# A change to a kernel

A Trainium2 kernel in raw Bass. Each change is traced through the code before it is run; then its result is given, and at the end why.

## The inputs

The reference program's inputs, by name, type and shape:

~~~text
x: float32 [64, 32, 512]
ctx_768: float32 [64, 257, 384]
L0_xattn_Wq: float32 [512, 1024]
L0_xattn_Wk: float32 [384, 1024]
L0_xattn_Wv: float32 [384, 1024]
L0_xattn_Wo: float32 [1024, 512]
L0_xattn_bo: float32 [512]
L0_attn_Wq: float32 [512, 1024]
L0_attn_Wk: float32 [512, 1024]
L0_attn_Wv: float32 [512, 1024]
L0_attn_Wo: float32 [1024, 512]
L0_attn_rel_bias_emb: float32 [32, 16]
L0_ffn_clip_x: float32 [1]
L0_ffn_clip_down: float32 [1]
L0_ffn_w_gate: float32 [1408, 512]
L0_ffn_w_up: float32 [1408, 512]
L0_ffn_w_down: float32 [512, 1408]
~~~

## The kernel

This version passes the check below. Parts that the changes do not touch are left out, as marked.

~~~python
from contextlib import ExitStack
import concourse.bass as bass
import numpy as np
from concourse import mybir
ALU = mybir.AluOpType
ACT = mybir.ActivationFunctionType
F32 = mybir.dt.float32
F32R = mybir.dt.float32r
BF16 = mybir.dt.bfloat16
I32 = mybir.dt.int32
AX_X = mybir.AxisListType.X
P = 128
EPS = 1e-5
RSQRT_SEED = 0x5F3759DF
ROUND = 1.5 * 2.0 ** 23
# ... lines 16 to 18 left out
        self.nc, self.at, self.end, self.where = nc, at, nc.sbuf_usable_end, {}
    def __call__(self, name, shape, dtype):
        size = int(np.prod(shape[1:])) * mybir.dt.size(dtype)
        self.where[name] = self.at
# ... lines 23 to 70 left out
    half, exact = BUCKETS // 2, BUCKETS // 4
# ... lines 72 to 117 left out
def gate_up_units(last=False):
# ... lines 119 to 131 left out
def build_kernel(nc, x, ctx_768, Wq, Wk, Wv, Wo, bo, a_Wq, a_Wk, a_Wv, a_Wo, rel_emb, clip_x, clip_down,
                 w_gate, w_up, w_down, out):
    NB, SQ, D = x.shape
    SK, DC = ctx_768.shape[1:]
    INNER = Wq.shape[1]
    HEADS, DH = 16, 64
    assert INNER == HEADS * DH and SQ == 32 and SK == 2 * P + 1
    TOK = NB * SQ
    TILES = TOK // P
    KD, KC, KI = D // P, DC // P, INNER // P
    SKP = SK + 1
    QSCALE = 1.0 / 8.0
    HID = w_gate.shape[0]
    FC = HID // P
    NCH = TOK // 512
# ... lines 147 to 149 left out
    out_rows = out.rearrange("b s d -> (b s) d")
    x1_dram = out_rows
    ctx = ExitStack()
    with ctx:
        def sem(name):
            return ctx.enter_context(nc.semaphore(name))
# ... lines 156 to 161 left out
        sb = Places(nc, base)
# ... lines 163 to 172 left out
        tiny = sb("tiny", [P, 16], F32)
        clips = sb("clips", [P, 2], F32)
        xmax = sb("xmax", [P, TILES], F32)
        PHASES = sb.at
        GROUP = 4
# ... lines 178 to 182 left out
        MIXED = sb.at
# ... lines 184 to 193 left out
        early = Places(nc, MIXED)
        wq = early("wq", [P, 2, KD, INNER], F32R)
        xnT = early("xnT", [P, 2, KD, GROUP, P], F32R)
        assert early.at <= HEADWORK
        wkT = early("wkT", [P, 2, KI, DC], F32R)
        qT = early("qT", [P, 2, KI, GROUP, P], F32R)
        STAGED = early.at
        assert sb.at <= STAGED
        staged = early("staged", [P, 4, GROUP, 2, HB], F32)
        x_in = early("x_in", [P, GROUP, D], F32)
        x_nrm4 = early("x_nrm4", [P, GROUP, D], F32)
        wk_raw = nc.alloc_sbuf_tensor_at("wk_raw", [P, KC, INNER], F32, offset=STAGED)
        rem_rows = nc.alloc_sbuf_tensor_at("rem_rows", [NB, DC], F32, offset=STAGED + KC * INNER * 4)
        sb = Places(nc, STAGED)
        wv = sb("wv", [P, KC, INNER], F32)
        wo_raw = nc.alloc_sbuf_tensor_at("wo_raw", [P, KI, D], F32, offset=sb.at)
        wo_low = sb("wo_low", [P, KI, D], F32R)
        wo_high = sb("wo_high", [P, KI, D], F32R)
        aT_low = sb("aT_low", [P, KI, P], F32R)
        aT_high = sb("aT_high", [P, KI, P], F32R)
        assert sb.at >= early.where["x_in"]
# ... lines 215 to 217 left out
        assert sb.at >= early.where["x_nrm4"]
        sb.at = max(sb.at, early.at)
# ... lines 220 to 226 left out
        c_raw1 = nc.alloc_sbuf_tensor_at("c_raw1", [P, 2, DC], F32, offset=X_BUFS)
# ... lines 228 to 230 left out
        sb = Places(nc, PHASES)
        KPB = P // BUCKETS
        w2_raw, w2_low, w2_high = {}, {}, {}
        def low_part(name, shape):
            w2_raw[name] = nc.alloc_sbuf_tensor_at(f"w2{name}_raw", shape, F32, offset=sb.at)
# ... lines 236 to 239 left out
        x_in2 = sb("x_in2", [P, GROUP, D], F32)
        high_part("q", [P, KD, INNER])
        for name, shape in (("k", [P, KD, INNER]), ("v", [P, KD, INNER]), ("o", [P, KI, D])):
# ... lines 243 to 249 left out
        spare = Places(nc, sb.where["v2_1"])
        w_stage = nc.alloc_sbuf_tensor_at("w_stage", [P, 2, D], F32, offset=spare.at)
        wd_stage = spare("wd_stage", [P, HID], F32)
        w_nat = nc.alloc_sbuf_tensor_at("w_nat", [P, 2, D], BF16, offset=spare.at)
        wd_nat = spare("wd_nat", [P, HID], BF16)
        w_turned = spare("w_turned", [P, FC, P], BF16)
        aT2 = sb("aT2", [P, 2, KI, P], F32R)
        assert spare.at <= sb.at
        bias = sb("bias", [P, HEADS, SQ], F32)
        x_res2 = sb("x_res2", [P, D], F32)
        assert sb.at == CT0_AT
        xnT2 = sb("xnT2", [P, 2, KD, GROUP, P], F32R)
        mx2 = sb("mx2", [P, GROUP, HEADS], F32)
        sum2 = sb("sum2", [P, HEADS], F32)
# ... lines 264 to 269 stand in the diff
        emb = nc.alloc_sbuf_tensor_at("emb", [P, KPB * HEADS], F32, offset=CT1_AT + P * SQ // KPB * 4)
        xn3_dram = nc.dram_tensor("normed_for_ffn", [GROUPS - 1, P, GROUP * D], F32, kind="Internal").ap()
        wd_dram = nc.dram_tensor("down_turned", [KD, P, HID], BF16, kind="Internal").ap()
        wgu_dram = nc.dram_tensor("gate_up_turned", [FC, P, 2 * KD * P], BF16, kind="Internal").ap()
        x2_all = nc.alloc_sbuf_tensor_at("x2_all", [P, TILES, D], F32, offset=PHASES)
        sb = Places(nc, PHASES)
        xn3_all = sb("xn3_all", [P, TILES, D], F32)
        wguT = sb("wguT", [P, FC, 2, KD, P], BF16)
        wdT = sb("wdT", [P, KD, FC, P], BF16)
        h_all = sb("h_all", [P, NCH, FC, 512], F32)
        xqT = sb("xqT", [P, KD, TOK], BF16)
        hq = [sb(f"hq{i}", [P, FC, 512], BF16) for i in range(2)]
        row = sb("row", [P, D], F32)
        gu_scale = sb("gu_scale", [P, 2 * FC], F32)
        hmax = sb("hmax", [P, NCH, FC], F32)
        sd_wide = sb("sd_wide", [P, KD, P], F32)
        assert sb.at <= CT0_AT + 2 * WIDE * KD * 4 and KD == NCH
        spare = Places(nc, sb.where["hq0"])
        x_stage = spare("x_stage", [P, 4, D], F32)
        xq_nat = spare("xq_nat", [P, 4, D], BF16)
# ... lines 290 to 298 stand in the diff
        s_wq = [sem(f"wq{h}_loaded") for h in range(2)]
        s_wvo = sem("wv_wo_bo_loaded")
        s_xres = sem("x_res_loaded")
        s_ctx = [sem(f"ctx{i}_loaded") for i in range(2)]
        s_out = sem("out_stored")
        s_const = sem("constants_ready")
        s_id16 = sem("bf16_identity_ready")
# ... lines 306 to 312 left out
        s_x2 = sem("x2_loaded")
# ... lines 314 to 317 left out
        s_blocks = sem("blocks_zeroed")
        s_pd = sem("probs_in_blocks")
        s_x3 = sem("x_normed_for_ffn")
        s_raw = sem("gate_up_rows_loaded")
        s_wclamp = sem("gate_up_clamped")
        s_wround = sem("gate_up_rounded")
        s_down_raw = sem("down_rows_loaded")
# ... lines 325 to 331 stand in the diff
        s_seen = sem("bank_seen")
        s_clip = sem("clips_loaded")
        s_step3 = sem("vector_step_ffn")
        s_sig = sem("clip_exponentials")
        s_amax = sem("own_max_ready")
# ... lines 337 to 343 stand in the diff
        s_xp = sem("x_group_normed")
        s_lnp = sem("group_norm_step")
        s_wqhi = sem("wq_high_ready")
        s_wqlo = sem("wq_low_ready")
        s_staged = [sem(f"qk_slot{i}_stored") for i in range(4)]
        s_qraw = sem("qk_tile_loaded")
        s_qhi = sem("qk_high_ready")
# ... lines 351 to 357 left out
        s_ln2 = sem("output_norm_step")
# ... lines 359 to 370 left out
        class Stage:
# ... lines 372 to 378 left out
            def __call__(self, unit, t=0, section="first"):
                places, _, _ = self.sections[section]
                b, n = places[unit]
                return b, self.before(b, t, section, n)
            def before(self, b, t, section, n=0):
                _, per, at = self.sections[section]
                return per[b] * t + (at[b] + n)
        PLAN1 = [("project", project_units(), 0, 1), ("first", cross_units("first"), 0, 1),
                 ("loop", cross_units("loop"), 1, TILES - 2), ("last", cross_units("last"), TILES - 1, 1),
# ... lines 388 to 391 left out
        CHUNKS = (3, 4, 4, 4)
        assert sum(CHUNKS) == FC + KD
# ... lines 394 to 396 left out
        U3 = Stage(U2.end, [("first", x_units() + [(("ROW",), "t0")], 0, 1),
                            ("loop", gate_up_units(), 0, NCH - 1),
                            ("last", gate_up_units(last=True), NCH - 1, 1),
                            ("down", down_units(), 0, 1)])
# ... lines 401 to 406 left out
        def full(eng, place):
            b, n = place
            eng.wait_ge(filled[b], n + 1)
            return bank[b], drained[b]
        def taken(eng, place):
            b, n = place
            eng.wait_ge(drained[b], n + 2)
# ... lines 414 to 602 left out
        def act_high(act, place, out, in_):
            ps, _ = full(act, place)
            nc.scalar.activation(out, in_(ps), ACT.Copy).then_inc(copied[place[0]], 1)
# ... lines 606 to 615 left out
        def act_group_qk(act, s, j):
            wait_slot(act, s, j)
            for c in range(KC):
                ps, free = full(act, project(("QK", s, j, c, 0)))
                nc.scalar.activation(staged[:, j % 4, :, 0, c * P:(c + 1) * P], tokens_of(ps), ACT.Copy).then_inc(free, 1)
        def act_wq_high(act, h):
            half = slice(512 * h, 512 * h + 512)
            act.wait_ge(s_wq[h], 16)
            nc.scalar.activation(wq[:, 0, :, half], wq_raw[:, :, half], ACT.Copy, scale=QSCALE).then_inc(s_wqhi, 1)
# ... lines 625 to 630 left out
        def act_qk_high(act, t, rg):
            act.wait_ge(s_qraw, 16 * t + 16)
            nc.scalar.activation(qk[:, 0, rg, :, :, :].rearrange("p c b (h q) -> p h (c b) q", h=4),
                                 raw[:, :, rg, :].rearrange("p h (a q) -> p h a q", q=SQ), ACT.Copy).then_inc(s_qhi, 1)
        def act_last_key(act, b, batch):
            later = remT[:, :, :, b:]
            one = later[:, :, :, batch:batch + 1] if isinstance(batch, int) else later[:, :, :, bass.ds(batch, 1)]
            nc.scalar.activation(cT[b % 2][:, :, :, 2 * P:SK], one, ACT.Copy).then_inc(s_key, 1)
        def act_last_scalars(act, b, batch):
            later = rem_sum[:, :, b:]
            one = later[:, :, batch:batch + 1] if isinstance(batch, int) else later[:, :, bass.ds(batch, 1)]
            nc.scalar.activation(c_last[:, b % 2, :].rearrange("p (c a) -> p c a", a=1), one, ACT.Copy).then_inc(s_last, 1)
# ... lines 643 to 667 left out
        def act_wo_high(act, h):
            act.wait_ge(s_wvo, 48)
            nc.scalar.activation(wo_high[:, 4 * h:4 * h + 4, :], wo_raw[:, 4 * h:4 * h + 4, :], ACT.Copy).then_inc(s_wohi, 1)
        def act_probs_last(act, t, b, section):
# ... lines 672 to 675 left out
            ps, free = full(act, U1(("PL", b), t, section))
            nc.scalar.activation(p_last[:], ps[:], ACT.Copy).then_inc(free, 1)
# ... lines 678 to 681 left out
        def act_cross_tile(act, t, section):
            begun, more = section != "first", section != "last"
            def exp(b, rg):
                bk, _ = U1(("S", b, rg), t, section)
# ... lines 686 to 688 left out
            def scale(b, rg):
                act.wait_ge(s_rden, 16 * t + (4 * b + rg + 1))
                nc.scalar.activation(probs[b % 2][:, rg, 0:SK], probs[b % 2][:, rg, 0:SK], ACT.Copy,
                                     scale=rden[:, rg:rg + 1]).then_inc(s_scaled, 1)
# ... lines 693 to 741 left out
        def dve_low(dve, place, split, out, high, in_):
            bk, _ = place
# ... lines 744 to 747 left out
        class Chain:
            def __init__(self, dve, done, counter=s_dve):
                self.dve, self.done, self.n, self.counter = dve, done, 0, counter
            def step(self, ins):
                ins.then_inc(self.counter, 1)
                self.n += 1
            def link(self, ins):
                self.step(ins)
                self.dve.wait_ge(self.counter, self.done + self.n)
# ... lines 757 to 763 left out
        def rsqrt_of(ch, stats, ln, tiles):
# ... lines 765 to 767 left out
            mean, spread, var, half, r, y = (ln[:, i, tiles] for i in range(6))
# ... lines 769 to 785 left out
        def dve_group_norm(dve, s, x, out):
            for i in range(GROUP):
                nc.vector.tensor_scalar(out[:, i, :], x[:, i, :], group_ln[:, 0, i:i + 1], group_ln[:, 4, i:i + 1],
                                        ALU.subtract, ALU.mult).then_inc(s_xp, 1)
# ... lines 790 to 795 left out
        def dve_group_qk(dve, s, j):
            wait_slot(dve, s, j)
            for c in range(KC):
                ps, free = full(dve, project(("QK", s, j, c, 1)))
                nc.vector.tensor_copy(staged[:, j % 4, :, 1, c * P:(c + 1) * P], tokens_of(ps)).then_inc(free, 1)
        def dve_wq_low(dve, h):
            half = slice(512 * h, 512 * h + 512)
            dve.wait_ge(s_wqhi, h + 1)
            nc.vector.scalar_tensor_tensor(wq[:, 1, :, half], wq_raw[:, :, half], QSCALE, wq[:, 0, :, half].bitcast(F32),
                                           ALU.mult, ALU.subtract).then_inc(s_wqlo, 1)
# ... lines 806 to 811 left out
        def dve_qk_low(dve, t, rg, section=None):
# ... lines 813 to 866 left out
        def dve_attended(dve, t, b, m, section):
# ... lines 868 to 870 left out
            ps, free = full(dve, U1(("PV", b, m), t, section))
            nc.vector.scalar_tensor_tensor(oT[:, m, :, (b - 1) % 4, :], p_last[:].rearrange("p (s q) -> p s q", q=SQ),
                                           c_last[:, (b - 1) % 2, m:m + 1], ps[:].rearrange("p (s q) -> p s q", q=SQ),
                                           ALU.mult, ALU.add).then_inc(free, 1)
        def dve_x_out(dve, t, section):
            ps, free = full(dve, U1(("WO",), t, section))
            dve.wait_ge(s_xb, t)
            dve.wait_ge(s_out, 16 * t)
            nc.vector.tensor_tensor(x_out[:], ps[:], x_res[:], ALU.add).then_inc(free, 1)
        def dve_cross_tile(dve, t, section):
            begun, more = section != "first", section != "last"
            def row_max(b, rg):
                ps, _ = full(dve, U1(("S", b, rg), t, section))
# ... lines 884 to 887 left out
            def norm(b, rg):
                dve.wait_ge(s_rden, 16 * t + (4 * b + rg + 1))
                nc.vector.tensor_scalar(probs[b % 2][:, rg, 0:SK], probs[b % 2][:, rg, 0:SK], rden[:, rg:rg + 1], None,
                                        ALU.mult).then_inc(s_normed, 1)
# ... lines 892 to 894 left out
            for b in range(4):
# ... lines 896 to 898 left out
                if section == "first" and b == 0:
                    nc.vector.memset(cT[1][:, :, :, SK:SKP].bitcast(F32), 0.0)
                    nc.vector.tensor_tensor(rem_sum[:], remT[:, 0, :, :].bitcast(F32), remT[:, 1, :, :].bitcast(F32),
                                            ALU.add).then_inc(s_remsum, 1)
# ... lines 903 to 959 left out
        def pool_split(pool, t, b, section):
# ... lines 961 to 970 left out
            G = nc.gpsimd
            G.tensor_tensor(flat(c_nat[i][:, 0, :, :]), flat(c_raw[i][:]), zero[:].to_broadcast([P, 2 * DC]),
                            ALU.add).then_inc(s_chi, 1)
# ... lines 974 to 976 left out
        def pool_bias(pool, t):
            pool.wait_ge(s_xres, 16 * t)
            nc.gpsimd.tensor_tensor(x_res[:], x_res[:], bo_all[:], ALU.add).then_inc(s_xb, 1)
# ... lines 980 to 994 left out
        def sp_project_all(sp):
# ... lines 996 to 1029 left out
            sp.dma_start(bo_all[:], bo.rearrange("(a n) -> a n", a=1).to_broadcast([P, D])).then_inc(s_wvo, 16)
            sp.dma_start(x_res[:], rows(x_rows, 0)).then_inc(s_xres, 16)
        def sp_cross_tile(sp, t, section):
# ... lines 1033 to 1049 left out
            if begun:
                sp_x1(sp, t, section)
                sp.dma_start(x_res[:], rows(x_rows, t)).then_inc(s_xres, 16)
# ... lines 1053 to 1059 left out
        def rows(ap, t, ahead=0):
            later = ap[ahead * P:, :]
            return later[t * P:(t + 1) * P, :] if isinstance(t, int) else later[bass.ds(t * P, P), :]
# ... lines 1063 to 1189 left out
        def act_copy(act, place, out):
            ps, free = full(act, place)
            nc.scalar.activation(out, ps[:], ACT.Copy).then_inc(free, 1)
# ... lines 1193 to 1207 left out
        def act_round_weights(act, c):
# ... lines 1209 to 1213 left out
            if c < FC:
                act.wait_ge(s_wclamp, 2 * c + 2)
                nc.scalar.activation(w_nat[:], w_stage[:], ACT.Copy, bias=-ROUND).then_inc(s_wround, 1)
            else:
                act.wait_ge(s_dclamp, c - FC + 1)
                nc.scalar.activation(wd_nat[:], wd_stage[:], ACT.Copy, bias=-ROUND).then_inc(s_wround, 1)
# ... lines 1220 to 1222 left out
        def act_weight(act, name):
            act.wait_ge(s_w2[name], 16)
            for raw_, high in zip(halves(w2_raw[name]), halves(w2_high[name])):
                nc.scalar.activation(high, raw_, ACT.Copy).then_inc(s_whigh, 1)
        def act_self_all(act):
            ps, free = full(act, own(("BIAS",)))
            nc.scalar.activation(bias[:].rearrange("p h k -> p k h"), ps[:].rearrange("p (k h) -> p k h", h=HEADS),
                                 ACT.Copy).then_inc(free, 1)
# ... lines 1231 to 1268 left out
        def dve_self_scores(dve, s, j):
            if (s, j) == (0, 0):
                taken(dve, own(("BIAS",)))
            for par in range(2):
                head = 2 * j + par
                ps, free = full(dve, own(("SC", s, j, par)))
                nc.vector.tensor_tensor(pr2[:, :, head, :], ps[:, 0:GROUP * SQ].rearrange("p (t k) -> p t k", k=SQ),
                                        bias[:, head:head + 1, :].to_broadcast([P, GROUP, SQ]), ALU.add).then_inc(free, 1)
        def dve_self_max(dve, s, i, ch):
            V = nc.vector
            if i == 0:
                for par in range(2):
                    taken(dve, own(("SC", s, 7, par)))
            ch.link(V.tensor_reduce(mx2[:, i, :], pr2[:, i, :, :], AX_X, ALU.max))
# ... lines 1283 to 1285 left out
        def dve_self_probs(dve, s, i, ch):
            V = nc.vector
            dve.wait_ge(s_exp, GROUP * s + i + 1)
            ch.link(V.tensor_reduce(sum2[:], pr2[:, i, :, :], AX_X, ALU.add))
            ch.link(V.reciprocal(sum2[:], sum2[:]))
            ch.link(V.tensor_tensor(pr2[:, i, :, :], pr2[:, i, :, :],
                                    sum2[:].rearrange("p (h a) -> p h a", a=1).to_broadcast([P, HEADS, SQ]), ALU.mult))
            if s + i == 0:
                dve.wait_ge(s_blocks, 2)
            else:
                for n in range(2):
                    full(dve, own(("A2",) + ((s, i - 1) if i else (s - 1, 3)) + (n,)))
            for b in range(4):
                r = slice(SQ * b, SQ * b + SQ)
# ... lines 1300 to 1304 left out
        def dve_self_out(dve, s, i, ch2):
            V = nc.vector
            t = GROUP * s + i
            ps, free = full(dve, own(("WO2", s, i)))
            dve.wait_ge(s_xres, 16 * t + 16 * (TILES + 1))
            if t == 0:
                dve.wait_ge(s_out, 16 * (TILES + 1))
            if s and i == 0:
                dve.wait_ge(s_x3st, 16 * s)
            V.tensor_tensor(x_out4[:, i, :], ps[:], x_res2[:], ALU.add).then_inc(free, 1)
            taken(dve, own(("WO2", s, i)))
            ch2.step(V.bn_stats(out_stats[:, i, :], x_out4[:, i, :]))
# ... lines 1317 to 1322 stand in the diff
            for i in range(tiles.start, tiles.stop):
                t = GROUP * s + i
                dst = xn3_all[:, t, :] if last else x_out4[:, i, :]
                if not last:
                    dve.wait_ge(s_out, 16 * t + 16 * (TILES + 2))
                V.tensor_scalar(dst, x_out4[:, i, :], out_ln[:, 0, i:i + 1], out_ln[:, 4, i:i + 1], ALU.subtract,
                                ALU.mult).then_inc(s_x3, 1)
            for i in range(tiles.start, tiles.stop):
                t = GROUP * s + i
                dst = xn3_all[:, t, :] if last else x_out4[:, i, :]
                dve.wait_ge(s_x3, t + 1)
                ch2.step(V.tensor_reduce(xmax[:, t:t + 1], dst, AX_X, ALU.max, apply_absolute_value=True))
        def clamp(data, inverse, out, link):
            V = nc.vector
            link(V.tensor_scalar(data, data, inverse, 127.0, ALU.mult, ALU.min))
            return V.tensor_scalar(out, data, -128.0, ROUND, ALU.max, ALU.add)
        def clamp_rounded(data):
            return nc.vector.tensor_scalar(data, data, ROUND + 127.0, ROUND - 128.0, ALU.min, ALU.max)
        def dve_gate_up_weights(dve, c, ch):
            V = nc.vector
            if c >= FC:
                n = c - FC
                dve.wait_ge(s_down_raw, 16 * n + 16)
                ch.link(V.tensor_reduce(wrow[:, 0:1], wd_stage[:], AX_X, ALU.max, apply_absolute_value=True))
                ch.link(V.tensor_scalar(wrow[:, 2:3], wrow[:, 0:1], 1.0 / 127.0, None, ALU.mult))
                ch.step(V.tensor_scalar(down_scale[:, n:n + 1], wrow[:, 2:3], 1.0, None, ALU.mult))
                ch.link(V.reciprocal(wrow[:, 4:5], wrow[:, 2:3]))
                clamp(wd_stage[:], wrow[:, 4:5], wd_stage[:], ch.link).then_inc(s_dclamp, 1)
                return
            dve.wait_ge(s_raw, 32 * c + 32)
            ch.link(V.tensor_reduce(wrow[:, 0:2], w_stage[:], AX_X, ALU.max, apply_absolute_value=True))
            ch.link(V.tensor_scalar(wrow[:, 2:4], wrow[:, 0:2], 1.0 / 127.0, None, ALU.mult))
            ch.step(V.tensor_scalar(gu_wscale[:, :, c:c + 1], wrow[:, 2:4].rearrange("p (w a) -> p w a", a=1), 1.0,
                                    None, ALU.mult))
            ch.link(V.reciprocal(wrow[:, 4:6], wrow[:, 2:4]))
            for w in range(2):
                clamp(w_stage[:, w, :], wrow[:, 4 + w:5 + w], w_stage[:, w, :], ch.link).then_inc(s_wclamp, 1)
        def bf16_blocks(ps, width):
            return ps[:].bitcast(BF16)[:, 0:width].rearrange("p (k n) -> p k n", n=P)
        def dve_turned(dve, c):
            if c:
                dve.wait_ge(s_wgu, 16 * c)
            units = [("GUT", c)] if c < FC else [("DT", c - FC, part) for part in range(2)]
            for part, unit in enumerate(units):
                ps, free = full(dve, own(unit))
                k = FC - 8 if part else 8
                nc.vector.tensor_scalar(w_turned[:, 8 * part:8 * part + k, :], bf16_blocks(ps, 2 * D)[:, 0:k, :], 1.0, None,
                                        ALU.mult).then_inc(free, 1)
# ... lines 1371 to 1375 left out
        def dve_self_all(dve):
            ch, ch2 = Chain(dve, 0, s_dve), Chain(dve, 0, s_ln2)
            for s in range(GROUPS):
                more = s < GROUPS - 1
                for j in range(8):
                    if j:
                        dve_self_scores(dve, s, j - 1)
                    if j == 0 and s:
                        dve_out_rsqrt(dve, slice(0, GROUP), ch2)
                        dve_out_norm(dve, s - 1, slice(0, GROUP), ch2)
# ... lines 1386 to 1410 left out
                dve_self_out(dve, s, 0, ch2)
                dve_self_attended(dve, s, 1)
                dve_self_probs(dve, s, 2, ch)
                dve_self_out(dve, s, 1, ch2)
                if not more:
                    dve_out_rsqrt(dve, slice(0, 2), ch2)
                dve_self_attended(dve, s, 2)
                if more:
                    dve_self_x(dve, s + 1)
                dve_self_probs(dve, s, 3, ch)
                dve_self_out(dve, s, 2, ch2)
                dve_self_attended(dve, s, 3)
                if not more:
                    dve_out_norm(dve, s, slice(0, 2), ch2)
# ... lines 1425 to 1431 stand in the diff
            sp.dma_start(x_in2[:], x1_dram[s * WIDE:(s + 1) * WIDE, :].rearrange("(t p) d -> p t d", p=P)).then_inc(s_xin, 16)
        def load_chunk(sp, c):
            if c >= FC:
                sp.dma_start(wd_stage[:], rows(w_down, c - FC)).then_inc(s_down_raw, 16)
                return
            for w, src in enumerate((w_gate, w_up)):
                sp.dma_start(w_stage[:, w, :], rows(src, c)).then_inc(s_raw, 16)
        def store_turned(sp, c):
            if c < FC:
                taken(sp, own(("GUT", c)))
                sp.dma_start(wgu_dram[c], w_turned[:, 0:2 * KD, :].rearrange("p k n -> p (k n)")).then_inc(s_wgu, 16)
            else:
                for part in range(2):
                    taken(sp, own(("DT", c - FC, part)))
                sp.dma_start(wd_dram[c - FC], w_turned[:].rearrange("p k n -> p (k n)")).then_inc(s_wgu, 16)
        def sp_self_all(sp):
            load_chunk(sp, 0)
            full(sp, own(("BIAS",)))
            load_w2(sp, "v")
            load_w2(sp, "o")
            for s in range(GROUPS):
                more = s < GROUPS - 1
                if more:
                    for i in range(GROUP):
                        full(sp, own(("XT", s, i)))
                    sp.wait_ge(s_out, 16 * (GROUP * (s + 2) + 1))
                    load_x1_group(sp, s + 1)
                sp.dma_start(x_res2[:], rows(x1_dram, GROUP * s)).then_inc(s_xres, 16)
                if s:
                    sp.wait_ge(s_x3, GROUP * s)
                    sp.wait_ge(s_ln2, (GROUP + 18 + GROUP) * s)
                    sp.dma_start(xn3_dram[s - 1], x_out4[:].rearrange("p t d -> p (t d)")).then_inc(s_x3st, 16)
                first = sum(CHUNKS[:s])
                for c in range(first, first + CHUNKS[s]):
                    if c + 1 < first + CHUNKS[s]:
# ... lines 1467 to 1469 left out
                for i in range(GROUP):
                    t = GROUP * s + i
                    taken(sp, own(("WO2", s, i)))
                    sp.dma_start(rows(x1_dram, t), x_out4[:, i, :]).then_inc(s_out, 16)
                    if i < GROUP - 1:
                        sp.dma_start(x_res2[:], rows(x1_dram, t + 1)).then_inc(s_xres, 16)
                    if not more and i == 0:
                        sp.wait_ge(s_wgu, 16 * (FC + KD))
                        sp.dma_start(wdT[:].rearrange("p c k n -> p c (k n)"), wd_dram.rearrange("c p n -> p c n")).then_inc(s_wguback, 16)
                        sp.dma_start(wguT[:].rearrange("p c w k n -> p c (w k n)"), wgu_dram.rearrange("c p n -> p c n")).then_inc(s_wguback, 16)
                        sp.wait_ge(s_x3st, 16 * (GROUPS - 1))
                        sp.dma_start(xn3_all[:, 0:GROUP * (GROUPS - 1), :].rearrange("p (s t) d -> p s (t d)", t=GROUP),
# ... lines 1482 to 1488 stand in the diff
            pe.wait_ge(s_xround, 2 * turn + (half + 1))
            ps, done = empty(pe, U3(("XQ", half), n, section))
            for k in range(KD):
                for t in range(2):
                    m = pe.transpose(bf16_blocks(ps, 2 * D)[:, 2 * k + t, :], xq_nat[:, 2 * half + t, k * P:(k + 1) * P],
                                     ident16[:])
            m.then_inc(done, 1)
        def pe_gate_up(pe, n, section):
            for b in ("q0", "q1"):
                pe.wait_ge(drained[b], U3.before(b, n, section, 1))
            for i in range(FC):
                for w in range(2):
                    ps, done = empty(pe, U3(("GU"[w], i), n, section))
                    for k in range(KD):
# ... lines 1503 to 1510 stand in the diff
            for c in range(KD):
                m = pe.matmul(ps[:, c * P:(c + 1) * P], sd_wide[:, c, :], ident[:], start=True, stop=True)
            m.then_inc(done, 1)
            pe.wait_ge(s_wguback, 32)
            for half in range(2):
                pe_x(pe, half, 0, "first", 0)
            with pe.Fori(0, NCH - 1) as n:
                pe_gate_up(pe, n, "loop")
            pe_gate_up(pe, NCH - 1, "last")
            for n in range(NCH):
                banks = [empty(pe, U3(("DN", n, m), 0, "down")) for m in range(4)]
# ... lines 1522 to 1538 stand in the diff
            later = xn3_all[:, 2 * half:, :]
            act.wait_ge(s_xround, 2 * turn + (half - 1))
            act.sem_inc(s_seen, 1)
# ... lines 1542 to 1548 stand in the diff
            ps, free = full(act, U3(("XQ", half), n, section))
            act.sem_inc(s_seen, 1)
            first_token = turn * 512
            later = xqT[:, :, 256 * half:]
            dst = later[:, :, 0:256] if isinstance(turn, int) else later[:, :, bass.ds(first_token, 256)]
            nc.scalar.activation(dst, bf16_blocks(ps, 2 * D).rearrange("p (k t) n -> p k (t n)", t=2),
                                 ACT.Copy).then_inc(free, 1)
        def act_gate_up(act, n, section):
            for i in range(FC):
                empty(act, U3(("U", i), n, section))
# ... lines 1559 to 1600 stand in the diff
                return h_all[:, bass.ds(n, 1), i:i + 1, :].rearrange("p a b n -> p (a b n)")
            def h_max(i, count=2):
                taken(dve, U3(("U", i), n, section))
                first = i + 1 - count
                return V.tensor_reduce(hmax[:, bass.ds(n, 1), first:i + 1],
                                       h_all[:, bass.ds(n, 1), first:i + 1, :], AX_X, ALU.max, apply_absolute_value=True)
            for i in range(FC):
                taken(dve, U3(("G", i), n, section))
# ... lines 1609 to 1622 stand in the diff
            ch = Chain(dve, 0, s_step3)
            V.tensor_reduce(tiny[:, 4:5], xmax[:], AX_X, ALU.max).then_inc(s_amax, 1)
            V.tensor_copy(sd_wide[:], down_scale[:].rearrange("p (c a) -> p c a", a=1).to_broadcast([P, KD, P])).then_inc(s_wide, 1)
            dve.wait_ge(s_sig, 1)
            ch.link(V.tensor_scalar(tiny[:, 2:4], tiny[:, 0:2], 1.0, None, ALU.add))
            ch.link(V.reciprocal(tiny[:, 2:4], tiny[:, 2:4]))
            dve.wait_ge(s_amax_all, 1)
# ... lines 1630 to 1637 stand in the diff
            assert ch.n == BEFORE_LOOP3
            with dve.Fori(0, NCH - 1) as n:
                dve_gate_up(dve, n, "loop")
            dve_gate_up(dve, NCH - 1, "last")
            ch = Chain(dve, BEFORE_LOOP3, s_step3)
            dve.wait_ge(s_hmax, NCH)
            V.tensor_reduce(tiny[:, 8:9], hmax[:].rearrange("p a b -> p (a b)"), AX_X, ALU.max).then_inc(s_amax, 1)
# ... lines 1645 to 1696 stand in the diff
            sp_project_all(sp)
            sp_cross_tile(sp, 0, "first")
            with sp.Fori(1, TILES - 1) as t:
                sp_cross_tile(sp, t, "loop")
            sp_cross_tile(sp, TILES - 1, "last")
            sp.wait_ge(s_blocks, 1)
            for i in range(KPB):
                sp.dma_start(emb[BUCKETS * i:BUCKETS * (i + 1), HEADS * i:HEADS * (i + 1)], rel_emb).then_inc(s_emb, 16)
# ... lines 1705 to 1708 left out
        def _(pool):
            G = nc.gpsimd
            G.memset(ident[:], 0.0).then_inc(s_pool, 1)
            G.memset(zero[:], 0.0).then_inc(s_const, 1)
            pool.wait_ge(s_pool, 1)
            G.affine_select(out=ident[:], in_=ident[:], compare_op=ALU.not_equal, fill=1.0, base=0,
                            pattern=[[-1, P]], channel_multiplier=1).then_inc(s_const, 1)
            pool.wait_ge(s_const, 2)
            pool_cross_tile(pool, 0, "first")
            with pool.Fori(1, TILES - 1) as t:
                pool_cross_tile(pool, t, "loop")
            pool_cross_tile(pool, TILES - 1, "last")
            full(pool, U1(("S", 3, 3), TILES - 1, "last"))
            G.memset(emb[:], 0.0).then_inc(s_blocks, 1)
            pool_bias(pool, TILES)
            full(pool, U1(("WO",), TILES, "tail"))
            G.memset(pd2[:], 0.0).then_inc(s_blocks, 1)
            pool_ffn(pool)
        @block.tensor
        def _(pe):
# ... lines 1729 to 1732 left out
            pe_cross_tile(pe, 0, "first")
            with pe.Fori(1, TILES - 1) as t:
                pe_cross_tile(pe, t, "loop")
            pe_cross_tile(pe, TILES - 1, "last")
# ... lines 1737 to 1740 left out
        def _(act):
            act_project_all(act)
            act_cross_tile(act, 0, "first")
            with act.Fori(1, TILES - 1) as t:
                act_cross_tile(act, t, "loop")
            act_cross_tile(act, TILES - 1, "last")
# ... lines 1747 to 1750 left out
        def _(dve):
# ... lines 1752 to 1755 left out
            dve_cross_tile(dve, 0, "first")
            with dve.Fori(1, TILES - 1) as t:
                dve_cross_tile(dve, t, "loop")
            dve_cross_tile(dve, TILES - 1, "last")
# ... lines 1760 to 1781 left out
~~~

## The check

Each version is built for the chip and then run in the instruction-level simulator with its race detector on. The run must end, and the outputs must be finite and agree with the reference within bounds. A version can fail by a data race, a semaphore race, a deadlock, NaN or inf, wrong values, a read of memory that it has not written, or a refusal by the build. The simulator fills memory that was never written with NaN and refuses most reads of bytes that still belong to an earlier tile. The race detector takes semaphore waits and drains, with what follows from them, as order. Queue order serves between TensorE's matmuls and transposes, except in the row-tile case below; on another engine it does not order a compute instruction's write after an earlier compute instruction's read, whatever the distance. It also counts as data races, when nothing orders them, two engines on one PSUM bank and 32-partition quadrant, reads included; two matmuls from different row tiles of one tiling mode into one bank and quadrant; and two Pool instructions in which different Q7 cores both read or both write the same 16 partitions, the cores being counted from each operand's start partition. A wait on an engine's compute instruction covers its earlier compute instructions. Most reads of SBUF or PSUM bytes last written under another tensor's name are refused, padding included.

## Change 1, to the kernel above

~~~diff
--- before.py
+++ after.py
@@ -264,6 +264,7 @@
         wrow = sb("wrow", [P, 8], F32)
         out_stats = sb("out_stats", [P, GROUP, 6], F32)
         out_ln = sb("out_ln", [P, 6, GROUP], F32)
+        last_stats = sb("last_stats", [P, 2], F32)
         gu_wscale = sb("gu_wscale", [P, 2, FC], F32)
         down_scale = sb("down_scale", [P, NCH], F32)
         chosen = nc.alloc_sbuf_tensor_at("chosen", [P, SQ // KPB, P], F32, offset=CT1_AT)
@@ -290,9 +291,10 @@
         assert spare.at <= sb.where["row"]
         spare = Places(nc, X_BUFS)
         silu = [spare(f"silu{i}", [P, 512], F32) for i in range(4)]
+        hq += [nc.alloc_sbuf_tensor_at(f"hq{i}", [P, FC, 512], BF16, offset=sb.where["h_all"] + (i - 2) * FC * 1024)
+               for i in range(2, NCH)]
         spare = Places(nc, sb.where["xqT"])
-        y_sb = [spare(f"y_sb{i}", [P, D], F32) for i in range(4)]
-        o_sb = [spare(f"o_sb{i}", [P, D], F32) for i in range(4)]
+        y_sb = [[spare(f"y_sb{i}_{m}", [P, D], F32) for m in range(4)] for i in range(2)]
         s_wk = sem("wk_loaded")
         s_rem = sem("last_keys_loaded")
         s_last = sem("last_key_scalars")
@@ -325,7 +327,8 @@
         s_dclamp = sem("down_clamped_above")
         s_xclamp = sem("x_clamped")
         s_xround = sem("x_rounded")
-        s_hclamp = sem("hidden_clamped")
+        s_hneg = sem("hidden_rounded_unclamped")
+        s_x1 = sem("first_x_step")
         s_hscaled = sem("hidden_scaled")
         s_xscaled = sem("x_scaled")
         s_hround = sem("hidden_rounded")
@@ -337,7 +340,7 @@
         s_amax_all = sem("max_over_partitions")
         s_wide = sem("down_scales_wide")
         s_o = sem("output_tile_ready")
-        s_store = [sem(f"output_stored{m}") for m in range(4)]
+        s_store = [[sem(f"output_stored{k}_{m}") for m in range(4)] for k in range(2)]
         s_gu = sem("gate_up_scales_ready")
         s_hmax = sem("hidden_max_ready")
         s_xin = sem("x_group_loaded")
@@ -1317,6 +1320,19 @@
         def dve_out_rsqrt(dve, tiles, ch2):
             dve.wait_ge(s_ln2, ch2.n)
             rsqrt_of(ch2, out_stats, out_ln, tiles)
+        def dve_last_rsqrt(dve, ch2):
+            V = nc.vector
+            i = GROUP - 1
+            mean, y, r, negative = (out_ln[:, k, i:i + 1] for k in (0, 5, 4, 3))
+            dve.wait_ge(s_ln2, ch2.n)
+            ch2.link(V.bn_aggr(last_stats[:, 0:2], out_stats[:, i, :]))
+            ch2.step(V.tensor_scalar(mean, last_stats[:, 0:1], 1.0, None, ALU.mult))
+            ch2.link(V.tensor_scalar(y, last_stats[:, 1:2], EPS, None, ALU.add))
+            ch2.step(V.tensor_scalar(negative, y, -0.5, None, ALU.mult))
+            ch2.link(V.tensor_scalar(r.bitcast(I32), y.bitcast(I32), -0.5, float(RSQRT_SEED), ALU.mult, ALU.add))
+            for _ in range(3):
+                ch2.link(V.scalar_tensor_tensor(y, r, negative, r, ALU.mult, ALU.mult))
+                ch2.link(V.scalar_tensor_tensor(r, y, 1.5, r, ALU.add, ALU.mult))
         def dve_out_norm(dve, s, tiles, ch2):
             V = nc.vector
             last = s == GROUPS - 1
@@ -1425,7 +1441,7 @@
                     dve_out_rsqrt(dve, slice(2, 3), ch2)
                 dve_self_out(dve, s, 3, ch2)
                 if not more:
-                    dve_out_rsqrt(dve, slice(3, 4), ch2)
+                    dve_last_rsqrt(dve, ch2)
                     dve_out_norm(dve, s, slice(2, 4), ch2)
             dve.wait_ge(s_ln2, ch2.n)
         def load_x1_group(sp, s):
@@ -1482,7 +1498,9 @@
                                      xn3_dram.rearrange("s p n -> p s n")).then_inc(s_x3back, 16)
                 if more:
                     load_chunk(sp, first + CHUNKS[s])
-        PIECES = ((0, 2), (2, 5), (5, 8), (8, FC))
+        PIECES = ((0, 1), (1, 3), (3, 5), (5, 8), (8, FC))
+        def on_scalar(n, p):
+            return n >= 2 and p >= 3
         def tokens(half):
             return slice(2 * half, 2 * half + 2)
         def pe_x(pe, half, n, section, turn):
@@ -1503,8 +1521,8 @@
                         m = pe.matmul(ps[:], wguT[:, i, w, k, :], xqT[:, k, bass.ds(n * 512, 512)],
                                       start=k == 0, stop=k == KD - 1)
                     m.then_inc(done, 1)
-                if i in (8, 10) and section == "loop":
-                    pe_x(pe, i // 2 - 4, n, section, n + 1)
+                if i in (6, 8) and section == "loop":
+                    pe_x(pe, i // 2 - 3, n, section, n + 1)
         def pe_ffn(pe):
             pe.wait_ge(s_wide, 1)
             ps, done = empty(pe, U3(("ROW",), 0, "first"))
@@ -1522,17 +1540,17 @@
                 def products(m, chunks):
                     ps, done = banks[m]
                     for i in chunks:
-                        out_ = pe.matmul(ps[:], hq[n % 2][:, i, m * P:(m + 1) * P], wdT[:, :, i, :], start=i == 0,
+                        out_ = pe.matmul(ps[:], hq[n][:, i, m * P:(m + 1) * P], wdT[:, :, i, :], start=i == 0,
                                          stop=i == FC - 1)
                     if chunks[-1] == FC - 1:
                         out_.then_inc(done, 1)
                 if n < 2:
                     for p, (i0, i1) in enumerate(PIECES):
-                        pe.wait_ge(s_hround, 4 * n + p + 1)
+                        pe.wait_ge(s_hround, len(PIECES) * n + p + 1)
                         for m in range(4):
                             products(m, range(i0, i1))
                 else:
-                    pe.wait_ge(s_hround, 4 * n + 4)
+                    pe.wait_ge(s_hround, len(PIECES) * (n + 1))
                     for m in range(4):
                         products(m, range(FC))
         def act_x_scale(act, half, turn):
@@ -1542,7 +1560,7 @@
             nc.scalar.activation(x_stage[:, tokens(half), :], later[:, bass.ds(4 * turn, 2), :], ACT.Copy,
                                  scale=tiny[:, 7:8], bias=ROUND).then_inc(s_xscaled, 1)
         def act_x_round(act, half, turn):
-            act.wait_ge(s_xclamp, 2 * turn + (half + 1))
+            act.wait_ge(s_xclamp, 2 * turn + (half - 1))
             nc.scalar.activation(xq_nat[:, tokens(half), :], x_stage[:, tokens(half), :], ACT.Copy,
                                  bias=-ROUND).then_inc(s_xround, 1)
         def act_x_take(act, half, n, section, turn):
@@ -1559,42 +1577,54 @@
                 ps, free = full(act, U3(("G", i), n, section))
                 nc.scalar.activation(silu[i % 4][:], ps[:], ACT.Silu, scale=gu_scale[:, i:i + 1]).then_inc(free, 1)
                 if section == "loop":
-                    if i in (1, 3):
+                    if i in (0, 2):
                         act_x_scale(act, i // 2, n + 1)
-                    if i in (6, 8):
-                        act_x_round(act, i // 2 - 3, n + 1)
-                    if i == 9:
-                        act_x_take(act, 0, n, section, n + 1)
-            if section == "loop":
-                act_x_take(act, 1, n, section, n + 1)
+                    if i in (4, 6):
+                        act_x_round(act, i // 2 - 2, n + 1)
+                    if i in (7, 9):
+                        act_x_take(act, i // 2 - 3, n, section, n + 1)
         def act_ffn(act):
             act.wait_ge(s_clip, 32)
             nc.scalar.activation(tiny[:, 0:2], clips[:], ACT.Exp, scale=-1.0).then_inc(s_sig, 1)
             act_copy(act, U3(("ROW",), 0, "first"), row[:])
             act.wait_ge(s_x3back, 16)
+            act.wait_ge(s_step3, INPUT_SCALE_AT)
+            late = tokens(1)
+            nc.scalar.activation(x_stage[:, late, :], xn3_all[:, late, :], ACT.Copy, scale=tiny[:, 7:8],
+                                 bias=ROUND).then_inc(s_x1, 1)
+            act.wait_ge(s_x1, 1)
+            nc.scalar.activation(xq_nat[:, late, :], x_stage[:, late, :], ACT.Copy, bias=-ROUND).then_inc(s_x1, 1)
+            act_x_take(act, 1, 0, "first", 0)
+            act.wait_ge(s_gu, 1)
             act.wait_ge(s_out, 16 + 32 * TILES)
-            for half in range(2):
-                act_x_round(act, half, 0)
-            for half in range(2):
-                act_x_take(act, half, 0, "first", 0)
-            act.wait_ge(s_gu, 1)
             with act.Fori(0, NCH - 1) as n:
                 act_gate_up(act, n, "loop")
             act_gate_up(act, NCH - 1, "last")
             act.wait_ge(s_step3, HIDDEN_SCALE_AT)
             for n in range(NCH):
                 for p, (i0, i1) in enumerate(PIECES):
-                    if p < 2:
-                        data = h_all[:, n, PIECES[p + 2][0]:PIECES[p + 2][1], :]
+                    if (n, p) != (0, 0):
+                        data = h_all[:, n, i0:i1, :]
                         nc.scalar.activation(data, data, ACT.Copy, scale=tiny[:, 11:12], bias=ROUND).then_inc(s_hscaled, 1)
-                    act.wait_ge(s_hclamp, 4 * n + p + 1)
-                    if n >= 2 and p == 0:
-                        full(act, U3(("DN", n - 2, 3), 0, "down"))
-                    nc.scalar.activation(hq[n % 2][:, i0:i1, :], h_all[:, n, i0:i1, :], ACT.Copy,
-                                         bias=-ROUND).then_inc(s_hround, 1)
-        def dve_x(dve, half, ch):
-            data = xn3_all[:, 2 * half:2 * half + 2, :]
-            clamp(data, tiny[:, 7:8], x_stage[:, tokens(half), :], ch.link).then_inc(s_xclamp, 1)
+                for p, (i0, i1) in enumerate(PIECES):
+                    if on_scalar(n, p):
+                        act.wait_ge(s_hscaled, len(PIECES) * n + p)
+                        act.wait_ge(s_hround, len(PIECES))
+                        nc.scalar.activation(hq[n][:, i0:i1, :], h_all[:, n, i0:i1, :], ACT.Copy,
+                                             bias=-ROUND).then_inc(s_hneg, 1)
+        def rounded_to_bf16(out, data, link):
+            V = nc.vector
+            link(V.tensor_scalar(out, data, -ROUND, 127.0, ALU.add, ALU.min))
+            return V.tensor_scalar(out, out, -128.0, None, ALU.max)
+        def dve_first_x(dve, ch):
+            V = nc.vector
+            early, late = tokens(0), tokens(1)
+            ch.link(V.tensor_scalar(x_stage[:, early, :], xn3_all[:, early, :], tiny[:, 7:8], ROUND, ALU.mult, ALU.add))
+            rounded_to_bf16(xq_nat[:, early, :], x_stage[:, early, :], ch.link).then_inc(s_xround, 1)
+            dve.wait_ge(s_x1, 2)
+            V.tensor_scalar(xq_nat[:, late, :], xq_nat[:, late, :], 127.0, -128.0, ALU.min, ALU.max).then_inc(s_xround, 1)
+            ps, free = full(dve, U3(("XQ", 0), 0, "first"))
+            V.tensor_copy(xqT[:, :, 0:256], bf16_blocks(ps, 2 * D).rearrange("p (k t) n -> p k (t n)", t=2)).then_inc(free, 1)
         def dve_gate_up(dve, n, section):
             V = nc.vector
             def h_of(i):
@@ -1609,14 +1639,17 @@
                 ps, free = full(dve, U3(("U", i), n, section))
                 V.scalar_tensor_tensor(h_of(i), ps[:], gu_scale[:, FC + i:FC + i + 1], silu[i % 4][:], ALU.mult,
                                        ALU.mult).then_inc(free, 1)
-                if i and i % 2 == 0:
+                if i and section == "last":
+                    h_max(i - 1, 1)
+                elif i and i % 2 == 0:
                     h_max(i - 1)
-                if i in (4, 6) and section == "loop":
-                    half = i // 2 - 2
+                if i in (2, 4) and section == "loop":
+                    half = i // 2 - 1
                     dve.wait_ge(s_xscaled, 2 * n + (half + 1))
                     clamp_rounded(x_stage[:, tokens(half), :]).then_inc(s_xclamp, 1)
             h_max(FC - 1, 1).then_inc(s_hmax, 1)
-        BEFORE_LOOP3 = 6
+        INPUT_SCALE_AT = 4
+        BEFORE_LOOP3 = INPUT_SCALE_AT + 2
         HIDDEN_SCALE_AT = BEFORE_LOOP3 + 2
         def dve_ffn(dve):
             V = nc.vector
@@ -1630,8 +1663,8 @@
             ch.link(V.tensor_scalar(tiny[:, 6:7], tiny[:, 5:6], tiny[:, 2:3], 1.0 / 127.0, ALU.mult, ALU.mult))
             ch.link(V.reciprocal(tiny[:, 7:8], tiny[:, 6:7]))
             dve.wait_ge(s_x3back, 16)
-            for half in range(2):
-                dve_x(dve, half, ch)
+            assert ch.n == INPUT_SCALE_AT
+            dve_first_x(dve, ch)
             V.tensor_scalar(gu_scale[:], gu_wscale[:].rearrange("p w c -> p (w c)"), tiny[:, 6:7], None,
                             ALU.mult).then_inc(s_gu, 1)
             dve.wait_ge(s_gu, 1)
@@ -1645,52 +1678,66 @@
             dve.wait_ge(s_amax_all, 2)
             ch.link(V.tensor_scalar(tiny[:, 10:11], tiny[:, 9:10], tiny[:, 3:4], 1.0 / 127.0, ALU.mult, ALU.mult))
             ch.link(V.reciprocal(tiny[:, 11:12], tiny[:, 10:11]))
-            def outputs(k):
+            def pieces(c):
+                for p, (i0, i1) in enumerate(PIECES):
+                    data, out = h_all[:, c, i0:i1, :], hq[c][:, i0:i1, :]
+                    if on_scalar(c, p):
+                        dve.wait_ge(s_hneg, 2 * (c - 2) + p - 2)
+                        V.tensor_scalar(out, out, 127.0, -128.0, ALU.min, ALU.max).then_inc(s_hround, 1)
+                        continue
+                    if (c, p) == (0, 0):
+                        ch.link(V.tensor_scalar(data, data, tiny[:, 11:12], ROUND, ALU.mult, ALU.add))
+                    else:
+                        dve.wait_ge(s_hscaled, len(PIECES) * c + p)
+                    rounded_to_bf16(out, data, ch.link).then_inc(s_hround, 1)
+            def scaled(k, m):
+                ps, free = full(dve, U3(("DN", k, m), 0, "down"))
+                if k >= 2:
+                    dve.wait_ge(s_store[k % 2][m], 16)
+                V.tensor_tensor(y_sb[k % 2][m][:], ps[:], row[:], ALU.mult).then_inc(free, 1)
+            def summed(k, m):
+                y = y_sb[k % 2][m]
+                taken(dve, U3(("DN", k, m), 0, "down"))
+                V.tensor_tensor(y[:], y[:], x2_all[:, 4 * k + m, :], ALU.add).then_inc(s_o, 1)
+            pieces(0)
+            taken(dve, U3(("ROW",), 0, "first"))
+            ch.link(V.tensor_scalar(row[:], row[:], tiny[:, 10:11], None, ALU.mult))
+            pieces(1)
+            for m in range(4):
+                scaled(0, m)
+            dve.wait_ge(s_x2, 16)
+            for m in range(4):
+                summed(0, m)
+            pieces(2)
+            for m in range(4):
+                scaled(1, m)
+            pieces(3)
+            for m in range(4):
+                summed(1, m)
+            for k in (2, 3):
                 for m in range(4):
-                    ps, free = full(dve, U3(("DN", k, m), 0, "down"))
-                    if k:
-                        dve.wait_ge(s_o, 4 * (k - 1) + m + 1)
-                    V.tensor_tensor(y_sb[m][:], ps[:], row[:], ALU.mult).then_inc(free, 1)
-            for c in range(NCH):
-                for p, (i0, i1) in enumerate(PIECES):
-                    data = h_all[:, c, i0:i1, :]
-                    if p < 2:
-                        clamp(data, tiny[:, 11:12], data, ch.link).then_inc(s_hclamp, 1)
-                    else:
-                        dve.wait_ge(s_hscaled, 2 * c + p - 1)
-                        clamp_rounded(data).then_inc(s_hclamp, 1)
-                if c == 0:
-                    taken(dve, U3(("ROW",), 0, "first"))
-                    ch.link(V.tensor_scalar(row[:], row[:], tiny[:, 10:11], None, ALU.mult))
-                else:
-                    outputs(c - 1)
-            outputs(NCH - 1)
+                    scaled(k, m)
+                    if m:
+                        summed(k, m - 1)
+                summed(k, 3)
         def pool_ffn(pool):
             G = nc.gpsimd
             pool.wait_ge(s_amax, 1)
             G.partition_all_reduce(tiny[:, 5:6], tiny[:, 4:5], P, bass.bass_isa.ReduceOp.max).then_inc(s_amax_all, 1)
             pool.wait_ge(s_amax, 2)
             G.partition_all_reduce(tiny[:, 9:10], tiny[:, 8:9], P, bass.bass_isa.ReduceOp.max).then_inc(s_amax_all, 1)
-            pool.wait_ge(s_x2, 16)
-            for k in range(NCH):
-                for m in range(4):
-                    taken(pool, U3(("DN", k, m), 0, "down"))
-                    if k:
-                        pool.wait_ge(s_store[m], 16 * k)
-                    if 4 * k + m:
-                        pool.wait_ge(s_o, 4 * k + m)
-                    G.tensor_tensor(o_sb[m][:], y_sb[m][:], x2_all[:, 4 * k + m, :], ALU.add).then_inc(s_o, 1)
         def sp_ffn(sp):
             sp.wait_ge(s_out, 16 + 32 * TILES)
             sp.wait_ge(s_xscaled, 2 * (NCH - 1))
-            sp.wait_ge(s_xclamp, 2)
+            sp.wait_ge(s_xround, 2)
             sp.dma_start(x2_all[:], x1_dram.rearrange("(t p) d -> p t d", p=P)).then_inc(s_x2, 16)
             for k in range(NCH):
                 for m in range(4):
                     sp.wait_ge(s_o, 4 * k + m + 1)
-                    sp.dma_start(rows(out_rows, 4 * k + m), o_sb[m][:]).then_inc(s_store[m], 16)
+                    sp.dma_start(rows(out_rows, 4 * k + m), y_sb[k % 2][m][:]).then_inc(s_store[k % 2][m], 16)
             for m in range(4):
-                sp.wait_ge(s_store[m], 16 * NCH)
+                for k in range(2):
+                    sp.wait_ge(s_store[k][m], 32)
         block = ctx.enter_context(nc.Block())
         @block.sync
         def _(sp):
~~~

### Trace

1. Hunks in order.
   - `last_stats`: 8 new bytes after `out_ln`.
   - `hq[2]`, `hq[3]` are laid over `h_all`. `o_sb` goes, and `y_sb` becomes 2 x 4 tiles over `xqT`.
   - Semaphores: `s_hclamp` out, `s_hneg` and `s_x1` in, `s_store` 2 x 4.
   - `dve_last_rsqrt` replaces the `slice(3, 4)` call.
   - `PIECES` has five entries; `on_scalar` is added.
   - PE: transposes at i = 6, 8; `hq[n]`; new `s_hround` counts.
   - ACT: `s_xclamp` count, loop positions, first x half, scaling and `s_hneg` rounding.
   - DVE: `dve_first_x`, single maxima in the last section, clamp positions, `INPUT_SCALE_AT`.
   - DVE `pieces`, `scaled` and `summed` replace `outputs`; the Pool adds are removed; SP waits and stores change.

2. Sizes. `CHUNKS` sums to 15 = FC + KD. `k = FC - 8` and D = 512 with KD = NCH = 4 give FC = 11. One chunk of `h_all` is 11*512*4 = 22528 bytes, and one `hq` is 11*1024 = 11264. So `hq[2]` and `hq[3]` exactly fill chunk 0. `xqT` is 4*2048*2 = 16384 bytes and eight `y_sb` tiles are 8*2048 = 16384, so they fit. `last_stats` moves `gu_wscale` and `down_scale`. The end of that region is not printed, so no sum can be formed.

3. `dve_last_rsqrt`. `ch2.step(V.bn_stats(...))` is covered by `dve.wait_ge(s_ln2, ch2.n)`. `bn_aggr` is linked, and the `mean` step is covered by the link on `y`. The `negative` step is followed by a linked seed, so both are complete before the loop. The loop forms (r * -0.5v) * r in `y`, then (y + 1.5) * r in `r`. The original v is no longer needed. `out_ln` indices 0 and 4 are what `dve_out_norm` reads. SP's wait of 26*s reaches only s = 3, before this call. Values and order agree.

4. `s_step3` counts. The four links ending in `reciprocal(tiny[:, 7:8])` give 4, matching the assert and ACT's `wait_ge(s_step3, INPUT_SCALE_AT)`. `dve_first_x` links twice, giving 6 = `BEFORE_LOOP3`. After the loop two links give 8 = `HIDDEN_SCALE_AT`. All increments come from VectorE.

5. First x block. ACT reads tiles 2, 3 of `xn3_all` after `s_x3back` and writes the late half of `x_stage`. It waits for `s_x1` 1, then writes late `xq_nat`, and `s_x1` becomes 2. VectorE waits for 2, clamps in place and raises `s_xround` to 2. The early half is linked between each pair. Values beyond 256 lose bits in bf16, but stay outside [-128, 127] and are then clamped. PE waits for 1 and 2.

6. Could moving `wait_ge(s_out, 16 + 32 * TILES)` below these writes expose an outgoing store? `silu`, at `X_BUFS`, is still written after it. `x_stage` was already written by VectorE without it. For `xq_nat` and `xqT` the placement of `x_out4` is left out. The printed `t == 0` wait on `s_out` suggests that it shares bytes with `x_out`, but this does not settle the address. Nothing printed shows an overlap. Older PE and SP users of the other bytes are ordered through `s_step3` 4 and `s_x3back`, since SP waits for `s_wgu` before issuing that load.

7. XQ banks. VectorE now drains `XQ` 0 of turn 0, ACT drains `XQ` 1. PE waits `drained[b]` for q0 and q1 before `pe_gate_up`, and later ACT takes need later fills, so the `drained` increments have an order. Two readers in one bank would collide by the Trainium skill's PSUM page. The separate names q0 and q1, each waited on for one unit, indicate separate banks. The moved transposes keep their order within q0 and q1.

8. Loop trip n = 0.
   - ACT i = 0 needs `s_xround` >= 1 and i = 2 needs >= 2, both from VectorE after its reads.
   - VectorE clamps at i = 2 and 4 on `s_xscaled` 1 and 2.
   - ACT rounds at i = 4 and 6 on `s_xclamp` 2*1-1 = 1 and 2.
   - PE transposes after i = 6 and 8 on `s_xround` 3 and 4; ACT takes at 7 and 9.
   
   At n = 1 the clamp waits are 3, 4 and the transpose waits 5, 6. At n = 2 they are 5, 6 and 7, 8. No wait points to later work: VectorE i = 4 needs only Silu 4, which ACT issued before its i = 4 round. The old `xq_nat` contents are read by PE before ACT's fill wait on `XQ` 1, so ACT's rewrite is ordered.

9. `x2_all` overwrites `xn3_all`. SP waits for `s_xscaled` 6, covering all ACT reads, and `s_xround` 2, covering VectorE's read of tiles 0, 1. That closes.

10. Maxima. In the last section i = 1..10 gives `h_max(i - 1, 1)` for columns 0..9, and the final call adds 10. The loop form covers pairs up to 9, then 10. Every column is written.

11. Hidden scaling. ACT skips (0, 0), so piece (n, p) is increment 5n + p, exactly the wait in `pieces`. VectorE scales (0, 0) with a link. For c = 2, `s_hneg` waits are 1, 2; for c = 3, 3, 4. PE waits 5n + p + 1 for n < 2, then 15 and 20. VectorE makes all 20 increments in order.

12. Is `hq[2]` written over live `h_all` chunk 0? ACT waits `s_hround` 5, which means all of `pieces(0)` is complete, including the waits on ACT's own scaling of chunk 0. VectorE's reads of chunk 0 are inside `ch.link`, which waits for them. PE reads only bytes written as `hq`. `hq[0]` and `hq[1]` lie over `x_stage` and `xq_nat`; their last readers precede the last gate and up matmuls, which precede `s_hmax` 4 and so `s_amax_all` 2.

13. Outputs. `scaled(0, m)` needs `DN` 0, and PE needs only `s_hround` 5 for it. `scaled(1, m)` needs 10, done before it. `scaled(2, m)` follows `pieces(3)`. No cycle appears. `summed` waits `taken`, so the in-place add follows the multiply, and `s_x2` is waited first. `scaled(2, m)` waits `s_store[0][m]` 16, `scaled(3, m)` waits `s_store[1][m]` 16. `s_o` rises in the order SP expects, and the final 32 is two stores. The VectorE add has no PSUM operand, and its multiply has one. PE finished with `xqT` before `DN` fills.

14. Semaphores grow by five net; the total is not printed, and the Trainium skill gives 256 per core. The riskiest access is the write of `hq[2]` over chunk 0, closed by `act.wait_ge(s_hround, len(PIECES))` and the links in `rounded_to_bf16`. What remains open is the unprinted address of `x_out4` and the shift of `gu_wscale` and `down_scale`. No fault follows from the printed lines, so the forecast is a pass.

Verdict before the run: it passes the check (chance of passing: 85 in 100).

### Result

The version passed the check. It also gave the right result on a Trainium2 chip.

## Why change 1 passed

A near version failed with a semaphore race:

~~~text
SemaphoreRace: SP (I-691) increments semaphore 174:output_stored0 from 16 to 32 and is not ordered after DVE (I-12049)'s wait for it >= 16, which can be met by SP (I-683) (incremented it to 16) and also by this update: on hardware the wait may pass after either.
~~~

From that version to this one:

~~~diff
--- before.py
+++ after.py
@@ -341,5 +341,5 @@
         s_wide = sem("down_scales_wide")
         s_o = sem("output_tile_ready")
-        s_store = [sem(f"output_stored{m}") for m in range(4)]
+        s_store = [[sem(f"output_stored{k}_{m}") for m in range(4)] for k in range(2)]
         s_gu = sem("gate_up_scales_ready")
         s_hmax = sem("hidden_max_ready")
@@ -1694,5 +1694,5 @@
                 ps, free = full(dve, U3(("DN", k, m), 0, "down"))
                 if k >= 2:
-                    dve.wait_ge(s_store[m], 16 * (k - 1))
+                    dve.wait_ge(s_store[k % 2][m], 16)
                 V.tensor_tensor(y_sb[k % 2][m][:], ps[:], row[:], ALU.mult).then_inc(free, 1)
             def summed(k, m):
@@ -1735,7 +1735,8 @@
                 for m in range(4):
                     sp.wait_ge(s_o, 4 * k + m + 1)
-                    sp.dma_start(rows(out_rows, 4 * k + m), y_sb[k % 2][m][:]).then_inc(s_store[m], 16)
+                    sp.dma_start(rows(out_rows, 4 * k + m), y_sb[k % 2][m][:]).then_inc(s_store[k % 2][m], 16)
             for m in range(4):
-                sp.wait_ge(s_store[m], 16 * NCH)
+                for k in range(2):
+                    sp.wait_ge(s_store[k][m], 32)
         block = ctx.enter_context(nc.Block())
         @block.sync
~~~

The easiest place to break is the reuse of `y_sb[k % 2][m]`. `scaled(2, m)` overwrites the tile that the store of k = 0 reads, while the store of k = 1 may also be in flight.

The line that keeps it right is `dve.wait_ge(s_store[k % 2][m], 16)`, with a semaphore per parity and column. For k = 2 only the k = 0 store has raised `s_store[0][m]`. Its next increment is the k = 2 store, which SP issues after `s_o` from `summed(2, m)`, and that follows the wait. The same holds for k = 3 on `s_store[1][m]`.

The near version had one `s_store[m]` and waited `16 * (k - 1)`. SP issues the k = 1 store as soon as `summed(1, m)` is done, with no wait for the k = 0 store. The message says so for `output_stored0`: SP I-691 takes it from 16 to 32, unordered after VectorE's wait for 16, which I-683 or I-691 can meet. These are likely the stores of k = 0 and k = 1 at m = 0.

The rule is in the message. The Trainium skill's DMA page gives the hardware ground: up to 16 engines finish independently, so a later DMA's early completions can fill an earlier one's count. The near version on a chip: not run.

The trace in hindsight. The forecast was right. Step 13 comes closest to the deciding place: it reads `s_store[0][m]` 16 and `s_store[1][m]` 16 and the final 32 as two stores, all correct on recount. It does not ask whether another store could meet those waits, which is the risk that the near version shows. Step 12 closes the overlay of `hq[2]` soundly.

Steps 6 and 14 leave the address of `x_out4` open, step 7 infers separate banks from the names q0 and q1, and steps 2 and 14 leave the shift of `gu_wscale` and `down_scale` and the semaphore total unsummed. All rest on left-out lines. The pass settles them for the check, and the correct chip result agrees.

To carry over. When a change double-buffers tiles that DMAs store from and lets two stores be in flight, check for each wait on a store semaphore that each later store's increment is ordered after the wait or after the increments that the wait counts; a semaphore per buffer, with the next store issued only after that wait, achieves this.
